# A change to a kernel

A Trainium2 kernel in raw Bass. Each change is traced through the code before it is run; then its result is given, and at the end why.

## The inputs

The reference program's inputs, by name, type and shape:

~~~text
x: float32 [8, 256, 256]
cond_2048: float32 [8, 512]
mask_BxSx1_fk1: float32 [8, 256, 1]
L0_cond_ln_g: float32 [256]
L0_cond_ln_b: float32 [256]
L0_cond_ada_w: float32 [768, 512]
L0_cond_ada_b: float32 [768]
L0_cond_in_proj_w: float32 [1024, 256]
L0_cond_conv_w: float32 [512, 4]
L0_cond_conv_b: float32 [512]
L0_cond_x_proj_w: float32 [96, 512]
L0_cond_dt_proj_w: float32 [512, 64]
L0_cond_dt_proj_b: float32 [512]
L0_cond_A_log: float32 [512, 16]
L0_cond_D_param: float32 [512]
L0_cond_out_proj_w: float32 [256, 512]
L1_cond_ln_w: float32 [256]
L1_cond_ln_b: float32 [256]
L1_cond_Wq: float32 [256, 256]
L1_cond_bq: float32 [256]
L1_cond_Wk: float32 [256, 256]
L1_cond_bk: float32 [256]
L1_cond_Wv: float32 [256, 256]
L1_cond_bv: float32 [256]
L1_cond_W_emb: float32 [512, 512]
L1_cond_b_emb: float32 [512]
L1_cond_ln2_w: float32 [256]
L1_cond_ln2_b: float32 [256]
L1_cond_W_out: float32 [256, 256]
L1_cond_b_out: float32 [256]
~~~

## The kernel

This version passes the check below. Parts that the changes do not touch are left out, as marked.

~~~python
from contextlib import ExitStack
import concourse.bass as bass
from concourse import mybir
F32 = mybir.dt.float32
BF16 = mybir.dt.bfloat16
ALU = mybir.AluOpType
ACT = mybir.ActivationFunctionType
AX = mybir.AxisListType
P = 128
NB, T, D, DI, N = 8, 256, 256, 512, 16
RANK, TAPS, HEADS = 64, 4, 8
DH = D // HEADS
KC = 512 // P
KD = D // P
DC = DI // P
TC = T // P
NQ = 4
UPC = N // NQ
U = DC * UPC
NU = NQ * T
EPS = 1e-5
BIG = 1e37
# ... lines 23 to 28 left out
LAST_B = NB - 1
NROW = (4 * D + NB * T) // P
COLS = {}
# ... lines 32 to 40 left out
def due(g, slot):
    b, at = divmod(g - slot, U)
    return b if at == 0 and 0 <= b < NB else None
# ... lines 44 to 53 left out
def due_by(g, slot, by):
    if g == U + slot + by:
        return 1
    b = due(g, slot)
    return None if b == 1 else b
# ... lines 59 to 63 left out
def build(nc, a, out):
    ctx = ExitStack()
    with ctx:
# ... lines 67 to 72 left out
        def sem(name):
            return ctx.enter_context(nc.semaphore(name))
# ... lines 75 to 100 left out
        u = sb("u", [P, 2, DC, T])
        zs = sb("zs", [P, 2, TC, DI])
        xdbl = sb("xdbl", [ONES_ROW + 1, T])
        conv = sb("conv", [P, DC, T])
        vln = conv
        dt, dtu = sb("dt", [P, 2, DC, T]), sb("dtu", [P, 2, DC, T])
        Br, Cr = sb("Br", [P, N, T]), sb("Cr", [P, N, T])
        hs = sb("hs", [P, DBUF, NQ, T])
        yg = sb("yg", [P, DC, T])
# ... lines 110 to 114 left out
        xh = sb("xh", [P, TC, D])
# ... lines 116 to 120 left out
        vm = sb("vm", [P, TC, D])
# ... lines 122 to 133 left out
        PX = ps("PX", [P, 2, T])
        PY = ps("PY", [P, 2, T])
        PZ = ps("PZ", [P, 2, T])
        staged = hs[:, 5:10].rearrange("p s n t -> p (s n t)")
        adaT = staged[:, 0:3 * KC * D].rearrange("p (k s e) -> p k s e", k=KC, s=3)
# ... lines 139 to 145 stand in the diff
        s_ld_w = sem("ld_w")
        s_ld_post = sem("ld_post")
        s_pool_const = sem("pool_const")
# ... lines 149 to 151 left out
        s_mod_mm = sem("mod_mm")
# ... lines 153 to 165 left out
        s_xhat_ready = sem("xhat_ready")
        s_xT_mm = sem("xT_mm")
        s_xn_ready = sem("xn_ready")
# ... lines 169 to 174 stand in the diff
        s_xdbl_ready = sem("xdbl_ready")
        s_bc_stored = sem("bc_stored")
        s_dt_mm = sem("dt_mm")
# ... lines 178 to 183 stand in the diff
        s_dt_ready = sem("dt_ready")
        s_da_ready = sem("da_ready")
        s_dbu_first = sem("dbu_first")
# ... lines 187 to 207 left out
        s_v_mm = sem("v_mm")
# ... lines 209 to 213 left out
        s_v_ready = sem("v_ready")
# ... lines 215 to 230 left out
        s_yh_ready = sem("yh_ready")
        s_yT_mm = sem("yT_mm")
# ... lines 233 to 236 left out
        b_loaded, c_loaded = [sem(f"b_loaded{q}") for q in range(UPC)], [sem(f"c_loaded{q}") for q in range(UPC)]
# ... lines 238 to 240 left out
        s_last_yg = sem("last_yg")
# ... lines 242 to 249 left out
        def pcol(name, lo=0, hi=None):
            s, e = COLS[name]
            return par[:, s + lo:(e if hi is None else s + hi)]
# ... lines 253 to 258 left out
        def z_bank(b):
            return ring[:, 0, 2:4, :] if b == LAST_B else PZ
        def v_bank(b):
            return ring[:, 1, 0:2, :] if b == LAST_B else PY
# ... lines 263 to 276 left out
        def _(sp):
# ... lines 278 to 282 left out
            def broadcast_b(b, q):
                if b >= 1:
                    sp.wait_ge(s_dbu_ready, U * b - UPC + q)
                sp.dma_start(Br[:, NQ * q:NQ * q + NQ],
                             bc_dram[b % 2, NQ * q:NQ * q + NQ].unsqueeze(0).to_broadcast([P, NQ, T])).then_inc(b_loaded[q], 16)
            def broadcast_c(b, q):
                if b >= 1:
                    last = U * b - UPC + q
# ... lines 291 to 297 left out
            def broadcast_bc(b):
# ... lines 299 to 301 left out
                if b == 0:
                    broadcast_b(b, 0)
                    for q in range(1, UPC):
                        broadcast_b(b, q)
                        broadcast_c(b, q - 1)
                    broadcast_c(b, UPC - 1)
                else:
                    for q in range(UPC):
                        broadcast_b(b, q)
                    for q in range(UPC):
# ... lines 312 to 319 left out
                sp.dma_start(out[b].rearrange("(c p) d -> p c d", p=P), fin[:, :, :]).then_inc(s_out_stored, 16)
            def load_seg(tile, src, seg, n, sem):
                sp.dma_start(tile, src[:, seg:seg + n].rearrange("(k p) e -> p k e", p=P)).then_inc(sem, 16)
# ... lines 323 to 330 stand in the diff
            sp.dma_start(wxp[:, :, :], a["xp_wT"].rearrange("(k p) e -> p k e", p=P)).then_inc(s_ld_w, 16)
            sp.dma_start(wdt[0:RANK, :], a["dt_wT"]).then_inc(s_ld_w, 16)
            sp.dma_start(wdt[ONES_ROW:ONES_ROW + 1, :], a["dt_b"].unsqueeze(0)).then_inc(s_ld_w, 16)
            load_x(1)
            sp.dma_start(gb8[:, :], a["ada_b"][2 * D:3 * D].unsqueeze(0).to_broadcast([NB, D])).then_inc(s_ld_emb, 16)
            load_seg(adaT[:, :, 2], a["ada_wT"], 2 * D, D, s_ld_emb)
            load_seg(embT[:, :, 0], a["W_emb"], 0, D, s_ld_emb)
            load_seg(embT[:, :, 1], a["W_emb"], D, D, s_ld_emb)
# ... lines 339 to 345 left out
            for at, n, lo in ((0, 4 * D, 0), (4 * D, NB * T, 4 * D // P)):
                sp.dma_start(rows_dram[:, at:at + n].rearrange("s (p k) -> p s k", p=P),
                             parts[:, :, lo:lo + n // P]).then_inc(s_split_stored, 16)
# ... lines 349 to 372 left out
        def _(pool):
# ... lines 374 to 386 left out
            def rstd(ready, b, mv, ve, rs, nb, ve_sem, rs_sem, nbp_sem):
                pool.wait_ge(ready, 2 * TC * (b + 1))
                nc.gpsimd.tensor_scalar(ve[:, :], mv[:, :, 1], EPS, None, ALU.add).then_inc(ve_sem, 1)
# ... lines 390 to 392 left out
                nc.gpsimd.tensor_tensor(nb[:, :], mv[:, :, 0], rs[:, :], ALU.mult).then_inc(nbp_sem, 1)
                pool.wait_ge(nbp_sem, b + 1)
                nc.gpsimd.tensor_scalar(nb[:, :], nb[:, :], -1.0, None, ALU.mult).then_inc(rs_sem, 1)
            def rstd0(b):
                if b >= 1:
                    pool.wait_ge(s_xhat_ready, TC * b)
                rstd(s_st0_ready, b, mv0, ve0, rs0, nb0, s_ve0_ready, s_rs0_ready, s_nbp0)
            def softplus_sum(b, h):
                pool.wait_ge(s_vln_ready, 2 * b + h + 1)
                half = slice(2 * h, 2 * h + 2)
                nc.gpsimd.tensor_tensor(dt[:, b % 2, half], dt[:, b % 2, half], vln[:, half], ALU.add).then_inc(
                    s_dt_sum, 1)
                pool.wait_ge(s_dt_sum, 2 * b + h + 1)
                nc.gpsimd.tensor_tensor(dtu[:, b % 2, half], dt[:, b % 2, half], u[:, b % 2, half],
                                        ALU.mult).then_inc(s_dtu_ready, 1)
                pool.wait_ge(s_dtu_ready, 2 * b + h + 1)
                nc.gpsimd.memset(dt[:, b % 2, half, 0:1], BIG).then_inc(s_dt_ready, 1)
# ... lines 410 to 414 left out
            def inputs_of(b, i):
                g, dc, q = U * b + i, i // UPC, i % UPC
# ... lines 417 to 422 stand in the diff
                    pool.wait_ge(s_emb_mm, 2)
                if dc == 0:
                    pool.wait_ge(b_loaded[q], 16 * (b + 1))
                if g >= DBUF:
                    pool.wait_ge(s_y_acc, sums_until(g - DBUF))
                nc.gpsimd.tensor_tensor(
                    hs[:, g % DBUF], dtu[:, b % 2, dc, :].unsqueeze(1).to_broadcast([P, NQ, T]),
                    Br[:, NQ * q:NQ * q + NQ, :], ALU.mult).then_inc(s_dbu_ready, 1)
            def states_times_c(b, i):
                g, q = U * b + i, i % UPC
                pool.wait_ge(s_scan_done, g + 1)
                if i < 2 * UPC:
                    pool.wait_ge(c_loaded[q], 16 * (b + 1))
                nc.gpsimd.tensor_tensor(hs[:, g % DBUF], hs[:, g % DBUF], Cr[:, NQ * q:NQ * q + NQ, :],
                                        ALU.mult).then_inc(s_hc_pool, 1)
            def residual(b):
                pool.wait_ge(s_gated, b + 1)
                nc.gpsimd.tensor_tensor(x1[:, b % 2], x1[:, b % 2], xg[:, b % XBUF], ALU.add).then_inc(s_x1_ready, 1)
# ... lines 441 to 444 left out
            def rstd2(b):
                if b >= 1:
                    pool.wait_ge(s_yh_ready, TC * b)
                rstd(s_st2_ready, b, mv2, ve2, rs2, nb2, s_ve2_ready, s_rs2_ready, s_nbp2)
            for g in range(FIRST, LAST):
                if 0 <= g < NB * U:
                    inputs_of(g // U, g % U)
                if 0 <= g - BEHIND < NB * U and by_pool(g - BEHIND):
                    states_times_c((g - BEHIND) // U, (g - BEHIND) % U)
                for slot, step in ((-17, rstd0), (-1, softplus_0), (3, softplus_1), (26, residual), (28, rstd1),
                                   (40, rstd2)):
                    b = due(g, slot)
                    if b is not None and not (b == LAST_B and slot > 20) and not (b == LAST_B - 1 and step is rstd2):
                        step(b)
            def last_rstd(c, mv, ve, rs, nb, st_sem, rs_sem):
# ... lines 460 to 462 left out
                nc.gpsimd.tensor_tensor(nb[:, c:c + 1], mv[:, c, 0:1], rs[:, c:c + 1], ALU.mult).then_inc(rs_sem, 1)
# ... lines 464 to 467 left out
            pool.wait_ge(s_yh_ready, TC * LAST_B)
# ... lines 469 to 471 left out
        def _(act):
            def setup():
                act.wait_ge(s_ld_par, 32)
                nc.scalar.activation(cT[:, :, :], cT[:, :, :], ACT.Silu).then_inc(s_sc_ready, 1)
                nc.scalar.activation(Aneg[:, :], pcol("A_log"), ACT.Exp).then_inc(s_aexp_ready, 1)
            def normalize(dst, src, rs, nb, ready, cs=range(TC)):
                for c in cs:
                    nc.scalar.activation(dst[:, c, :], src[:, c, :], ACT.Identity, bias=nb[:, c:c + 1],
                                         scale=rs[:, c:c + 1]).then_inc(ready, 1)
# ... lines 481 to 485 left out
            def modulated(b):
# ... lines 487 to 489 left out
                for k in range(KD):
                    nc.scalar.activation(xnT[:, k, :], PX[:, k, :], ACT.Identity, bias=m0b[:, k, b:b + 1],
                                         scale=m0s[:, k, b:b + 1]).then_inc(s_xn_ready, 1)
            def conv_last_tap(b, h):
                act.wait_ge(s_xz_mm, 4 * b + h + 1)
                if b >= 1:
                    act.wait_ge(s_dt_sum, 2 * b - 1 + h)
                for e in range(2):
                    dc = 2 * h + e
                    nc.scalar.activation(conv[:, dc, :], xz_bank(b, h)[:, e, :], ACT.Identity, bias=pcol("conv_b", dc, dc + 1),
                                         scale=pcol("conv_w", TAPS * dc + 3, TAPS * dc + 4)).then_inc(s_conv0_ready, 1)
            def copy_z(b):
# ... lines 502 to 504 left out
                if b >= 2:
                    act.wait_ge(s_ygT_ready, DC * (b - 1))
                nc.scalar.activation(zs[:, b % 2, 0, :], flat(xz_bank(b, 2)), ACT.Copy).then_inc(s_z_ready, 1)
            def silu_z_first(b):
                if b == 0:
                    act.wait_ge(s_xz_mm, 3)
                    nc.scalar.activation(zs[:, 0, 0, :], flat(PZ), ACT.Silu).then_inc(s_z_ready, 2)
                else:
                    act.wait_ge(s_z_ready, 3 * b + 1)
                    nc.scalar.activation(zs[:, b % 2, 0, :], zs[:, b % 2, 0, :], ACT.Silu).then_inc(s_z_ready, 1)
# ... lines 515 to 520 stand in the diff
                    act.wait_ge(s_uD_ready, DC * (b - 1))
                nc.scalar.activation(u[:, b % 2], conv[:, :, :], ACT.Silu).then_inc(s_u_ready, 1)
            def copy_xdbl(b):
                act.wait_ge(s_xp_mm, b + 1)
                if b >= 1:
                    act.wait_ge(s_bc_stored, 16 * b)
                nc.scalar.activation(xdbl[0:ONES_ROW, :], PX[0:ONES_ROW, 0, :], ACT.Copy).then_inc(s_xdbl_ready, 1)
# ... lines 528 to 533 stand in the diff
                nc.scalar.activation(dt[:, b % 2, half], PX[:, :, :], ACT.Relu).then_inc(s_vpos_ready, 1)
                act.wait_ge(s_u_ready, b + 1)
# ... lines 536 to 541 stand in the diff
                nc.scalar.activation(vln[:, half], vln[:, half], ACT.Exp, scale=-1.0).then_inc(s_vexp_ready, 1)
                act.wait_ge(s_vexp_ready, 2 * b + h + 1)
                nc.scalar.activation(vln[:, half], vln[:, half], ACT.Ln, bias=1.0).then_inc(s_vln_ready, 1)
            def skip_term(b, dc):
                if DC * b + dc >= 2:
                    act.wait_ge(s_uD_added, DC * b + dc - 1)
                nc.scalar.activation(uD[:, dc % 2, :], u[:, b % 2, dc, :], ACT.Copy,
# ... lines 549 to 555 stand in the diff
                if g >= 2:
                    if by_pool(g - 2):
                        act.wait_ge(s_scan_done, g - 1)
                    else:
                        act.wait_ge(s_hc_dve, dve_units(g - 1))
                for j in range(NQ):
                    c = N * dc + NQ * q + j
                    ins = nc.scalar.activation(ring[:, g % 2, j, :], dt[:, b % 2, dc, :], ACT.Exp,
                                               scale=Aneg[:, c:c + 1])
                ins.then_inc(s_da_ready, 1)
            def copy_yg(b):
                for h, bank in ((0, z_bank(b)), (1, y_bank(b))):
# ... lines 568 to 571 left out
            def normalize1(b):
                act.wait_ge(s_rs1_ready, 2 * b + 2)
                if b >= 1:
                    act.wait_ge(s_yT_mm, b)
                normalize(xh, x1[:, b % 2], rs1, nb1, s_xh_ready)
            def normalize2(b):
                act.wait_ge(s_rs2_ready, 2 * b + 2)
                act.wait_ge(s_x1T_mm, b + 1)
                normalize(xh, yq, rs2, nb2, s_yh_ready)
            def norm1(b):
# ... lines 582 to 584 left out
                for k in range(KD):
                    nc.scalar.activation(xT_of(b)[:, k, :], z_bank(b)[:, k, :], ACT.Identity, bias=pcol("ln1_b", k, k + 1),
                                         scale=pcol("ln1_w", k, k + 1)).then_inc(s_xT_ready, 1)
            def exp_q(b):
                act.wait_ge(s_qsub_ready, b + 1)
                nc.scalar.activation(qe[:, :, :], qe[:, :, :], ACT.Exp).then_inc(s_qe_ready, 1)
            def exp_k(b):
                act.wait_ge(s_kmax_ready, b + 1)
                for k in range(KD):
                    nc.scalar.activation(ke[:, k, :], k_bank(b)[:, k, :], ACT.Exp, bias=kmax[:, k:k + 1],
                                         accum_out=ksum[:, k:k + 1]).then_inc(s_ke_ready, 1)
            def mask_v(b):
                act.wait_ge(s_v_mm, b + 1)
                for c in range(TC):
                    nc.scalar.activation(vm[:, c, :], v_bank(b)[:, c, :], ACT.Copy,
                                         scale=pcol("mask", TC * b + c, TC * b + c + 1)).then_inc(s_v_ready, 1)
            def copy_qT(b):
                act.wait_ge(s_qT_mm, b + 1)
                nc.scalar.activation(qT[:, :, :], z_bank(b)[:, :, :], ACT.Copy).then_inc(s_qT_ready, 1)
# ... lines 604 to 606 left out
            def silu_h(b):
                act.wait_ge(s_yT_mm, b + 1)
                act.wait_ge(s_emb_ready, 1 + 3 * KD)
                for k in range(KD):
                    nc.scalar.activation(xT_of(b)[:, k, :], z_bank(b)[:, k, :], ACT.Silu, bias=m1b[:, k, b:b + 1],
                                         scale=m1s[:, k, b:b + 1]).then_inc(s_hT_ready, 1)
# ... lines 613 to 615 left out
            def last_normalize2(c):
                act.wait_ge(s_last_rs2, 2 * c + 2)
                act.wait_ge(s_x1T_mm, NB)
                normalize(xhat, yq, rs2, nb2, s_yh_ready, (c,))
            def last_yg(dcs, bank):
                n = len(dcs)
                act.wait_ge(s_last_yback, dcs[-1] + 1)
                act.wait_ge(s_out_mm, LAST_B)
                nc.scalar.activation(yg[:, dcs[0]:dcs[0] + n, :], bank[:, 0:n, :], ACT.Copy).then_inc(s_last_yg, n)
            def last_copy_kT():
                act.wait_ge(s_kT_mm, NB)
# ... lines 627 to 634 stand in the diff
                normalize2(LAST_B - 1)
# ... lines 636 to 642 stand in the diff
                last_normalize2(0)
                last_normalize2(1)
                silu_h(LAST_B)
            def conv_last_tap_0(b):
                conv_last_tap(b, 0)
            def conv_last_tap_1(b):
                conv_last_tap(b, 1)
            def softplus_parts_0(b):
                softplus_parts(b, 0)
            def softplus_parts_1(b):
                softplus_parts(b, 1)
            def silus(b):
# ... lines 655 to 663 stand in the diff
                    silu_h(b - 3)
                nc.scalar.preload_act_table_set("natural_log_exp_and_others")
            setup()
# ... lines 667 to 672 stand in the diff
                        skip_term(b, dc)
                if g == LAST_B * U + 14:
                    last_yg((2,), PX)
                for slot, step in ((-17, normalize0), (-16, modulated), (-15, conv_last_tap_0), (-14, conv_last_tap_1),
# ... lines 677 to 687 stand in the diff
                if (g + 9) % U == 0 and 0 <= (g + 9) // U < NB + 3:
                    silus((g + 9) // U)
            last_steps()
        @block.vector
        def _(dve):
# ... lines 693 to 704 left out
            def conv_taps(b, h):
                dve.wait_ge(s_conv0_ready, DC * b + 2 * h + 2)
                for s in range(1, TAPS):
                    for e in range(2):
                        dc = 2 * h + e
                        if s > 1:
                            dve.wait_ge(s_tap_done, 3 * DC * b + 6 * h + 2 * (s - 2) + e + 1)
                        w = pcol("conv_w", TAPS * dc + 3 - s, TAPS * dc + 4 - s)
# ... lines 713 to 727 stand in the diff
                dve.wait_ge(s_da_ready, g + 1)
                if g == 0:
                    dve.wait_ge(s_dbu_first, 1)
# ... lines 731 to 734 left out
                V.tensor_tensor_scan(driven if by_pool(g) else decays, decays, driven, 0.0, ALU.mult, ALU.add).then_inc(
# ... lines 736 to 739 left out
                if i < 2 * UPC:
                    dve.wait_ge(c_loaded[q], 16 * (b + 1))
                V.tensor_tensor(hs[:, g % DBUF], ring[:, g % 2], Cr[:, NQ * q:NQ * q + NQ, :], ALU.mult).then_inc(s_hc_dve, 1)
            def gate_y(b, dc):
                dve.wait_ge(s_y_acc, U * b + UPC * (dc + 1))
# ... lines 745 to 747 left out
                V.tensor_tensor(ygT[:, :, P * dc:P * dc + P], YT[:, :, :], zs[:, b % 2, :, P * dc:P * dc + P],
                                ALU.mult).then_inc(s_ygT_ready, 1)
            def gate_x(b):
# ... lines 751 to 754 left out
                V.tensor_tensor(x1[:, b % 2], PY[:, :, :], gate[:, b % 2, :].unsqueeze(1).to_broadcast([P, TC, D]),
                                ALU.mult).then_inc(s_gated, 1)
# ... lines 757 to 759 left out
            def max_qk(b):
# ... lines 761 to 769 left out
                if b < LAST_B:
                    dve.wait_ge(s_k_mm, b + 1)
                    V.tensor_reduce(kmax[:, :], PZ[:, :, :], AX.X, ALU.max, negate=True).then_inc(s_kmax_ready, 1)
                if b == LAST_B:
                    dve.wait_ge(s_yh_ready, TC * b)
# ... lines 775 to 781 left out
            def head_blocks(b):
                dve.wait_ge(s_att_mm, b + 1)
                dve.wait_ge(s_krec_ready, b + 1)
                for k in range(KD):
                    V.scalar_tensor_tensor(att[:, k, :], k_bank(b)[:, 0, P * k:P * k + P], rk[:, k:k + 1], blockmask[:, :],
                                           ALU.mult, ALU.mult).then_inc(s_att_ready, 1)
# ... lines 788 to 791 left out
            def normalize_q(b):
# ... lines 793 to 795 left out
                V.tensor_tensor(yq[:, :, :].rearrange("p c (h e) -> p (c h) e", h=HEADS),
                                PY[:, :, :].rearrange("p c (h e) -> p (c h) e", h=HEADS),
                                rq[:, :, :].rearrange("p c h -> p (c h)").unsqueeze(2).to_broadcast(
                                    [P, TC * HEADS, DH]), ALU.mult).then_inc(s_yq_ready, 1)
# ... lines 800 to 802 left out
            def finish(b):
# ... lines 804 to 806 left out
                V.tensor_tensor(fin[:, :, :], PY[:, :, :], x1[:, b % 2], ALU.add).then_inc(s_fin_ready, 1)
            def setup_rows():
                lo, n = COLS["bias_rows"][0], NROW
                V.tensor_scalar(par[:, lo + 4 * D // P:lo + n], par[:, lo + 4 * D // P:lo + n], -1.0, MASKED, ALU.add,
                                ALU.mult).then_inc(s_split_step, 1)
                dve.wait_ge(s_split_step, 1)
                V.tensor_copy(parts[:, 0, :], par[:, lo:lo + n]).then_inc(s_split_step, 1)
                dve.wait_ge(s_split_step, 2)
                V.tensor_tensor(rest[:, :], par[:, lo:lo + n], parts[:, 0, :], ALU.subtract).then_inc(s_split_step, 1)
# ... lines 816 to 821 left out
            def setup():
                dve.wait_ge(s_aexp_ready, 1)
                V.tensor_scalar(Aneg[:, :], Aneg[:, :], -1.0, -1e-30, ALU.mult, ALU.min).then_inc(s_aneg_ready, 1)
                setup_rows()
                dve.wait_ge(s_mod_mm, 1)
                pm = PX[:, 0, 0:2 * KD * NB].rearrange("p (j b) -> p j b", b=NB)
                V.tensor_tensor(mods[:, 0:2 * KD, :], pm, over_batches(pcol("ada_b")), ALU.add).then_inc(s_mod_ready, 1)
                dve.wait_ge(s_mod_ready, 1)
                for k in range(KD):
                    for dst, w in ((m0s, "ln_g"), (m0b, "ln_b")):
                        V.tensor_scalar(dst[:, k, :], mods[:, KD + k, :], 1.0, pcol(w, k, k + 1), ALU.add,
                                        ALU.mult).then_inc(s_mod_ready, 1)
                dve.wait_ge(s_mod_ready, 1 + 2 * KD)
                for k in range(KD):
                    V.tensor_tensor(m0b[:, k, :], m0b[:, k, :], mods[:, k, :], ALU.add).then_inc(s_m0_ready, 2)
            def setup_gate8():
                dve.wait_ge(s_emb_mm, 2)
                V.tensor_tensor(gate8[:, :], PZ[0:NB, 1, :], gb8[:, :], ALU.add).then_inc(s_gate8_ready, 1)
            def add_emb_bias():
                dve.wait_ge(s_emb_mm, 2)
                pm = PZ[:, 0, 0:2 * KD * NB].rearrange("p (j b) -> p j b", b=NB)
                V.tensor_tensor(mods[:, 2 * KD:4 * KD, :], pm, over_batches(pcol("emb_b")),
                                ALU.add).then_inc(s_emb_ready, 1)
                dve.wait_ge(s_emb_ready, 1)
                for k in range(KD):
                    for dst, w in ((m1s, "ln2_w"), (m1b, "ln2_b")):
                        V.tensor_scalar(dst[:, k, :], mods[:, 2 * KD + k, :], 1.0, pcol(w, k, k + 1), ALU.add,
                                        ALU.mult).then_inc(s_emb_ready, 1)
                dve.wait_ge(s_emb_ready, 1 + 2 * KD)
                for k in range(KD):
                    V.tensor_tensor(m1b[:, k, :], m1b[:, k, :], mods[:, 3 * KD + k, :], ALU.add).then_inc(s_emb_ready, 1)
            def last_moments(c, st, mv, ve, src, st_sem):
# ... lines 854 to 857 left out
                V.tensor_scalar(ve[:, c:c + 1], mv[:, c, 1:2], EPS, None, ALU.add).then_inc(st_sem, 1)
                V.tensor_scalar(mv[:, c, 0:1], mv[:, c, 0:1], -1.0, None, ALU.mult).then_inc(st_sem, 1)
            def last_x1(c):
# ... lines 861 to 866 left out
                V.tensor_tensor(x1[:, i, c], last_half(c), gate[:, i, :], ALU.mult).then_inc(s_gated, 1)
                dve.wait_ge(s_gated, LAST_B + c + 1)
                V.tensor_tensor(x1[:, i, c], x1[:, i, c], xg[:, b % XBUF, c], ALU.add).then_inc(s_last_added, 1)
                dve.wait_ge(s_last_added, c + 1)
                last_moments(c, st1, mv1, ve1, x1[:, i], s_last_st1)
            def last_y(c):
                b = LAST_B
                dve.wait_ge(s_y_mm, b + c + 1)
                if c == 0:
                    dve.wait_ge(s_qrec_ready, b + 1)
                    dve.wait_ge(s_qT_mm, b + 1)
                    dve.wait_ge(s_yh_ready, TC * LAST_B)
                V.tensor_tensor(yq[:, c, :].rearrange("p (h e) -> p h e", h=HEADS),
                                last_half(c).rearrange("p (h e) -> p h e", h=HEADS),
                                rq[:, c, :].unsqueeze(2).to_broadcast([P, HEADS, DH]), ALU.mult).then_inc(s_last_added, 1)
                dve.wait_ge(s_last_added, TC + c + 1)
                last_moments(c, st2, mv2, ve2, yq, s_last_st2)
            def last_finish(c):
                i = LAST_B % 2
                dve.wait_ge(s_o_mm, LAST_B + c + 1)
                V.tensor_tensor(x1[:, i, c], last_half(c), x1[:, i, c], ALU.add).then_inc(s_last_out, 1)
            def last_steps():
                gate_y(LAST_B, DC - 1)
                last_x1(0)
                last_x1(1)
                head_blocks(LAST_B - 1)
                normalize_q(LAST_B - 1)
# ... lines 894 to 899 stand in the diff
                finish(LAST_B - 1)
                last_finish(0)
                last_finish(1)
            def conv_taps_0(b):
                conv_taps(b, 0)
            def conv_taps_1(b):
                conv_taps(b, 1)
            for g in range(FIRST, NB * U):
                if g == 0:
# ... lines 909 to 914 stand in the diff
                        gate_y(b, dc)
# ... lines 916 to 922 stand in the diff
                    setup()
                for at, step in ((3, setup_gate8), (8, add_emb_bias)):
                    if g == at:
                        step()
            last_steps()
        @block.tensor
        def _(pe):
            M = nc.tensor.matmul
            def keep_on(n, first=False):
                for i in range(n):
                    M(spare, ones3[:, 0:P], ones3[:, :], start=first and i == 0, stop=False, skip_group_check=True)
            def transposes(dst, src):
                for k in range(2):
# ... lines 936 to 954 stand in the diff
                pe.wait_ge(s_z_ready, 3)
                pe.wait_ge(s_tap_done, 3 * DC)
                for k in range(KC):
                    ins = M(PZ[0:NB, 1, :], cT[:, k, :], adaT[:, k, 2], start=(k == 0), stop=(k == KC - 1))
                ins.then_inc(s_emb_mm, 1)
                pm = PZ[:, 0, 0:2 * KD * NB].rearrange("p (j b) -> p j b", b=NB)
                setup_mods(pm, embT, 0).then_inc(s_emb_mm, 1)
            def transpose_x(b):
# ... lines 963 to 966 left out
                if b >= 1:
                    pe.wait_ge(s_vabs_ready, 2 * b)
                transposes(PX, xhat).then_inc(s_xT_mm, 1)
                if b == 0:
                    keep_on(8)
            def in_proj(b, h):
# ... lines 973 to 979 left out
                elif h == 0:
                    pass
                elif b == 1:
                    if h >= 2:
                        pe.wait_ge(s_tap_done, 3 * DC * b + 6 * (h - 1))
                elif h <= 2:
                    pe.wait_ge(s_tap_done, 3 * DC * b + 6 * h)
                else:
                    pe.wait_ge(s_z_ready, 3 * b + 1)
                if h < 2:
                    for e in range(2):
                        lo = P * (2 * h + e)
                        for k in range(KD):
                            ins = M(xz_bank(b, h)[:, e, :], win[:, k, lo:lo + P], xnT[:, k, :], start=(k == 0),
# ... lines 994 to 1000 left out
                if b == 0 and h == 3:
                    keep_on(12)
# ... lines 1003 to 1013 stand in the diff
            def dt_proj(b, h):
                if h == 0:
                    pe.wait_ge(s_xdbl_ready, b + 1)
                else:
                    pe.wait_ge(s_vabs_ready, 2 * b + 1)
                for e in range(2):
                    lo = P * (2 * h + e)
                    ins = M(PX[:, e, :], wdt[:, lo:lo + P], xdbl[:, :], start=True, stop=True)
                ins.then_inc(s_dt_mm, 1)
                if b == 0:
                    keep_on(8)
            def sum_states(b, i):
                g, dc, q = U * b + i, i // UPC, i % UPC
# ... lines 1027 to 1030 left out
                if q == 0:
                    pe.wait_ge(s_uD_ready, DC * b + dc + 1)
                    if DC * b + dc >= 1:
                        pe.wait_ge(s_ygT_ready, DC * b + dc)
# ... lines 1035 to 1038 left out
                for j in range(NQ):
                    for c in range(TC):
                        ins = M(YT[:, c, :], hs[:, g % DBUF, j, P * c:P * c + P], ident[:, :], is_transpose=True,
                                start=False, stop=(q == UPC - 1 and j == NQ - 1 and c == TC - 1),
                                skip_group_check=True)
                ins.then_inc(s_y_acc, 1)
            def transpose_back(b):
                pe.wait_ge(s_ygT_ready, DC * (b + 1))
# ... lines 1047 to 1049 left out
                elif b < LAST_B:
# ... lines 1051 to 1053 left out
                for h, bank in ((0, z_bank(b)), (1, y_bank(b))):
# ... lines 1055 to 1058 left out
            def out_proj(b):
                if b == 0:
                    pe.wait_ge(s_ld_post, 16 * 6)
                    pe.wait_ge(s_rows_ready, 48)
                pe.wait_ge(s_yg_ready, 2 * (b + 1))
                for c in range(TC):
                    ins = out_half(PY[:, c, :], c)
                ins.then_inc(s_out_mm, 1)
            def last_back(dcs, bank, until):
                pe.wait_ge(s_ygT_ready, DC * LAST_B + until)
# ... lines 1069 to 1081 left out
            def out_half(dst, c):
                for k in range(DC):
                    ins = M(dst, yg[:, k, P * c:P * c + P], wo[:, k, :], start=(k == 0), stop=(k == DC - 1))
                return ins
            def transpose_x1(b):
# ... lines 1087 to 1090 left out
                transposes(PZ, xh).then_inc(s_x1T_mm, 1)
# ... lines 1092 to 1104 left out
            def q_and_k(b):
# ... lines 1106 to 1110 left out
                for h in range(KD):
                    M(PZ[:, h, :], rows3[:, D + P * h:D + P * h + P], ones3[:, :], start=True, stop=False)
                    for k in range(KD):
                        M(PZ[:, h, :], wqkvo[:, 1, k, P * h:P * h + P], xT[:, k, :], start=False, stop=False)
                    ins = M(PZ[:, h, :], ones3[:, 0:P], rows3[:, 4 * D + T * b:4 * D + T * b + T], start=False, stop=True)
                ins.then_inc(s_k_mm, 1)
            def v_rows(b):
                pe.wait_ge(s_qsub_ready, b + 1)
                rows(PY, 2, b).then_inc(s_v_mm, 1)
            def transpose_qk(b):
# ... lines 1121 to 1126 stand in the diff
                for c in range(TC):
                    for h in range(KD):
                        lo = HEADS * c + HEADS // KD * h
                        ins = M(v_bank(b)[:, 0, lo:lo + HEADS // KD] if b == LAST_B else PZ[:, 1, lo:lo + HEADS // KD], qT[:, h, P * c:P * c + P], blockmask[:, 0::DH], start=True,
                                stop=True)
                return ins
            def k_times_v(b):
# ... lines 1134 to 1137 left out
                for h in range(KD):
                    for c in range(TC):
                        ins = M(k_bank(b)[:, 0, P * h:P * h + P], kT[:, c, P * h:P * h + P], vm[:, c, P * h:P * h + P],
                                start=(c == 0), stop=(c == TC - 1))
                ins.then_inc(s_att_mm, 1)
            def q_times_att(b):
                pe.wait_ge(s_att_ready, KD * (b + 1))
                for c in range(TC):
                    for h in range(KD):
                        ins = M(PY[:, c, P * h:P * h + P], qT[:, h, P * c:P * c + P], att[:, h, :], start=True,
                                stop=True)
                ins.then_inc(s_y_mm, 1)
            def transpose_y(b):
                pe.wait_ge(s_yh_ready, TC * (b + 1))
                if b + 1 < LAST_B:
                    pe.wait_ge(s_yg_ready, 2 * b + 3)
                transposes(PZ, xh).then_inc(s_yT_mm, 1)
# ... lines 1155 to 1161 left out
                    ins = nc.tensor.transpose(dst[:, k, P * c:P * c + P], src[:, c, P * k:P * k + P], ident[:, :])
                return ins
            def last_steps():
# ... lines 1165 to 1170 stand in the diff
                k_times_v(b - 1)
                for h in range(KD):
                    M(k[:, h, :], rows3[:, D + P * h:D + P * h + P], ones3[:, :], start=True, stop=False, skip_group_check=True)
# ... lines 1174 to 1184 stand in the diff
                bias_rows(y, 0)
                keep_on(4)
                for j in range(KD):
# ... lines 1188 to 1196 left out
                transposes(PX, ke).then_inc(s_kT_mm, 1)
                for c in range(TC):
                    ins = half_rows(v[:, c, :], 2, b, c)
                ins.then_inc(s_v_mm, 1)
                pe.wait_ge(s_qe_ready, NB)
                transposes(z, qe).then_inc(s_qT_mm, 1)
                pe.wait_ge(s_v_ready, TC * NB)
# ... lines 1204 to 1216 stand in the diff
                turn_half(z, xhat, 0)
                pe.wait_ge(s_yh_ready, TC * b + 2)
                turn_half(z, xhat, 1).then_inc(s_yT_mm, 1)
                for c in range(TC):
                    M(last_half(c), ones3[:, 0:P], rows3[:, 3 * D:4 * D], start=True, stop=False, skip_group_check=True)
                keep_on(6)
# ... lines 1223 to 1229 left out
            def in_proj_0(b):
                in_proj(b, 0)
            def in_proj_1(b):
                in_proj(b, 1)
            def in_proj_2(b):
                in_proj(b, 2)
            def in_proj_3(b):
                in_proj(b, 3)
            def dt_proj_0(b):
                dt_proj(b, 0)
            def dt_proj_1(b):
# ... lines 1241 to 1246 stand in the diff
                        sum_states(summed_after(g) // U, summed_after(g) % U)
# ... lines 1248 to 1259 stand in the diff
                    pe.wait_ge(s_vabs_ready, 2 * NB)
                    last_back((0, 1), PX, 2)
                if g == LAST_B * U + 14:
# ... lines 1263 to 1266 left out
def kernel(x, cond_2048, mask_BxSx1_fk1, L0_cond_ln_g, L0_cond_ln_b, L0_cond_ada_w, L0_cond_ada_b, L0_cond_in_proj_w,
# ... lines 1268 to 1286 left out
    arrays = {
        "x": x, "cT": np.asarray(cond_2048).T, "par": par, "ident": np.eye(P, dtype=np.float32),
        "blockmask": (heads[:, None] == heads[None, :]).astype(np.float32), "ada_wT": np.asarray(L0_cond_ada_w).T,
# ... lines 1290 to 1301 left out
~~~

## The check

Each version is built for the chip and then run in the instruction-level simulator with its race detector on. The run must end, and the outputs must be finite and agree with the reference within bounds. A version can fail by a data race, a semaphore race, a deadlock, NaN or inf, wrong values, a read of memory that it has not written, or a refusal by the build. The simulator fills memory that was never written with NaN and refuses most reads of bytes that still belong to an earlier tile.

## Change 1, to the kernel above

~~~diff
--- before.py
+++ after.py
@@ -139,7 +139,7 @@
         embT = staged[:, 3 * KC * D:5 * KC * D].rearrange("p (k s e) -> p k s e", k=KC, s=2)
         s_ld_par = sem("ld_par")
         s_ld_ident = sem("ld_ident")
-        s_ld_ada = sem("ld_ada")
+        s_ld_ada = [sem(f"ld_ada{i}") for i in range(2)]
         s_ld_emb = sem("ld_emb")
         s_ld_win2 = sem("ld_win2")
         s_ld_win = sem("ld_win")
@@ -169,6 +169,7 @@
         s_xz_mm = sem("xz_mm")
         s_conv0_ready = sem("conv0_ready")
         s_tap_done = sem("tap_done")
+        s_u_first = sem("u_first")
         s_u_ready = sem("u_ready")
         s_z_ready = sem("z_ready")
         s_xp_mm = sem("xp_mm")
@@ -178,6 +179,12 @@
         s_vpos_ready = sem("vpos_ready")
         s_vabs_ready = sem("vabs_ready")
         s_vexp_ready = sem("vexp_ready")
+        s_first_abs = sem("first_abs")
+        s_first_exp = sem("first_exp")
+        s_first_vln = sem("first_vln")
+        s_first_sum = sem("first_sum")
+        s_first_dtu = sem("first_dtu")
+        s_first_dt = sem("first_dt")
         s_vln_ready = sem("vln_ready")
         s_dt_sum = sem("dt_sum")
         s_dtu_ready = sem("dtu_ready")
@@ -323,8 +330,8 @@
             sp.dma_start(cT[:, :, :], a["cT"].rearrange("(k p) b -> p k b", p=P)).then_inc(s_ld_par, 16)
             sp.dma_start(par[:, :], a["par"]).then_inc(s_ld_par, 16)
             load_x(0)
-            load_seg(adaT[:, :, 0], a["ada_wT"], 0, D, s_ld_ada)
-            load_seg(adaT[:, :, 1], a["ada_wT"], D, D, s_ld_ada)
+            load_seg(adaT[:, :, 0], a["ada_wT"], 0, D, s_ld_ada[0])
+            load_seg(adaT[:, :, 1], a["ada_wT"], D, D, s_ld_ada[1])
             sp.dma_start(ident[:, :], a["ident"]).then_inc(s_ld_ident, 16)
             load_seg(win[:, :, 0:DI], a["in_wT"], 0, DI, s_ld_win)
             load_seg(win[:, :, DI:2 * DI], a["in_wT"], DI, DI, s_ld_win2)
@@ -417,6 +424,9 @@
                 if g == 0:
                     return
                 if g == 1:
+                    pool.wait_ge(s_first_dtu, 1)
+                    pool.wait_ge(s_first_dt, 1)
+                if g == UPC:
                     pool.wait_ge(s_dtu_ready, 1)
                     pool.wait_ge(s_dt_ready, 1)
                 if g == 5:
@@ -515,6 +525,10 @@
             def silu_z_second(b):
                 act.wait_ge(s_xz_mm, 4 * b + 4)
                 nc.scalar.activation(zs[:, b % 2, 1, :], flat(xz_bank(b, 3)), ACT.Silu).then_inc(s_z_ready, 1)
+            def silu_u_half(h):
+                act.wait_ge(s_tap_done, 6 * (h + 1))
+                half = slice(2 * h, 2 * h + 2)
+                nc.scalar.activation(u[:, 0, half], conv[:, half], ACT.Silu).then_inc((s_u_first, s_u_ready)[h], 1)
             def silu_u(b):
                 act.wait_ge(s_tap_done, 3 * DC * (b + 1))
                 if b >= 2:
@@ -528,6 +542,9 @@
             def softplus_parts(b, h):
                 half = slice(2 * h, 2 * h + 2)
                 act.wait_ge(s_dt_mm, 2 * b + h + 1)
+                if (b, h) == (0, 0):
+                    softplus_first()
+                    return
                 if b >= 2:
                     act.wait_ge(s_da_ready, U * (b - 1))
                     act.wait_ge(s_dtu_ready, 2 * (b - 1))
@@ -536,6 +553,21 @@
                 nc.scalar.activation(vln[:, half], PX[:, :, :], ACT.Abs).then_inc(s_vabs_ready, 1)
                 if (b, h) != (0, 1):
                     softplus_log(b, h)
+            def softplus_first():
+                act.wait_ge(s_u_ready, 1)
+                nc.scalar.activation(dt[:, 0, 0], PX[:, 0, :], ACT.Relu)
+                nc.scalar.activation(vln[:, 0], PX[:, 0, :], ACT.Abs).then_inc(s_first_abs, 1)
+                act.wait_ge(s_first_abs, 1)
+                nc.scalar.activation(vln[:, 0], vln[:, 0], ACT.Exp, scale=-1.0).then_inc(s_first_exp, 1)
+                act.wait_ge(s_first_exp, 1)
+                nc.scalar.activation(vln[:, 0], vln[:, 0], ACT.Ln, bias=1.0).then_inc(s_first_vln, 1)
+                nc.scalar.activation(dt[:, 0, 1], PX[:, 1, :], ACT.Relu).then_inc(s_vpos_ready, 1)
+                nc.scalar.activation(vln[:, 1], PX[:, 1, :], ACT.Abs).then_inc(s_vabs_ready, 1)
+            def softplus_second():
+                act.wait_ge(s_vabs_ready, 1)
+                nc.scalar.activation(vln[:, 1], vln[:, 1], ACT.Exp, scale=-1.0).then_inc(s_vexp_ready, 1)
+                act.wait_ge(s_vexp_ready, 1)
+                nc.scalar.activation(vln[:, 1], vln[:, 1], ACT.Ln, bias=1.0).then_inc(s_vln_ready, 1)
             def softplus_log(b, h):
                 half = slice(2 * h, 2 * h + 2)
                 act.wait_ge(s_vabs_ready, 2 * b + h + 1)
@@ -549,7 +581,11 @@
                                      scale=pcol("D_par", dc, dc + 1)).then_inc(s_uD_ready, 1)
             def decays(b, i):
                 g, dc, q = U * b + i, i // UPC, i % UPC
-                if i % (U // 2) == 0:
+                if g == 0:
+                    act.wait_ge(s_first_dt, 1)
+                elif g == UPC:
+                    act.wait_ge(s_dt_ready, 1)
+                elif i % (U // 2) == 0:
                     act.wait_ge(s_dt_ready, 2 * b + i // (U // 2) + 1)
                 if g == 0:
                     act.wait_ge(s_aneg_ready, 1)
@@ -627,8 +663,8 @@
                 nc.scalar.activation(kT[:, :, :], PX[:, :, :], ACT.Copy).then_inc(s_kT_ready, 1)
             def last_steps():
                 copy_qT(LAST_B - 1)
+                last_yg((3,), z_bank(LAST_B))
                 copy_kT(LAST_B - 1)
-                last_yg((3,), z_bank(LAST_B))
                 last_normalize1(0)
                 last_normalize1(1)
                 norm1(LAST_B)
@@ -636,7 +672,6 @@
                 exp_k(LAST_B)
                 last_copy_kT()
                 exp_q(LAST_B)
-                mask_v(LAST_B)
                 copy_qT(LAST_B)
                 nc.scalar.preload_act_table_set("silu_and_others")
                 silu_h(LAST_B - 1)
@@ -655,9 +690,11 @@
                 if b < NB:
                     silu_z_first(b)
                 if b == 0:
-                    silu_u(b)
+                    silu_u_half(0)
                 if b < NB:
                     silu_z_second(b)
+                if b == 0:
+                    silu_u_half(1)
                 if 1 <= b < NB:
                     silu_u(b)
                 if b >= 3:
@@ -667,6 +704,10 @@
             for g in range(FIRST, NB * U):
                 if 0 <= g < NB * U:
                     decays(g // U, g % U)
+                if g == 0:
+                    softplus_parts(0, 1)
+                if g == 1:
+                    softplus_second()
                 for dc in range(DC):
                     b = due(g, UPC * dc - 2)
                     if b is not None:
@@ -677,11 +718,13 @@
                                    (-11, copy_z), (-6, copy_xdbl), (-5, softplus_parts_0), (-3, softplus_parts_1),
                                    (19, copy_yg), (25, normalize1), (26, norm1), (30, exp_q), (30, exp_k), (31, mask_v), (32, copy_qT),
                                    (33, copy_kT), (38, normalize2)):
-                    late = 1 if step in (conv_last_tap_0, conv_last_tap_1) else 0
+                    late = 2 if step in (conv_last_tap_0, conv_last_tap_1) else 1 if step is modulated else 0
                     b = due_soon(g, slot) if step is normalize0 else due_by(g, slot, late)
+                    if (b, step) == (0, softplus_parts_1):
+                        continue
                     if b is not None:
                         step(b)
-                if g == 1:
+                if g == 2:
                     softplus_log(0, 1)
                 if g == LAST_B * U + 13:
                     last_yg((0, 1), PX)
@@ -713,15 +756,22 @@
                         V.scalar_tensor_tensor(conv[:, dc, s:], xz_bank(b, h)[:, e, 0:T - s], w, conv[:, dc, s:], ALU.mult,
                                                ALU.add).then_inc(s_tap_done, 1)
             def first_inputs():
-                dve.wait_ge(s_vln_ready, 1)
-                V.tensor_tensor(dt[:, 0, 0:2], dt[:, 0, 0:2], vln[:, 0:2], ALU.add).then_inc(s_dt_sum, 1)
-                dve.wait_ge(s_dt_sum, 1)
-                V.tensor_tensor(dtu[:, 0, 0:2], dt[:, 0, 0:2], u[:, 0, 0:2], ALU.mult).then_inc(s_dtu_ready, 1)
-                dve.wait_ge(s_dtu_ready, 1)
-                V.memset(dt[:, 0, 0:2, 0:1], BIG).then_inc(s_dt_ready, 1)
+                dve.wait_ge(s_first_vln, 1)
+                V.tensor_tensor(dt[:, 0, 0], dt[:, 0, 0], vln[:, 0], ALU.add).then_inc(s_first_sum, 1)
+                dve.wait_ge(s_first_sum, 1)
+                V.tensor_tensor(dtu[:, 0, 0], dt[:, 0, 0], u[:, 0, 0], ALU.mult).then_inc(s_first_dtu, 1)
+                dve.wait_ge(s_first_dtu, 1)
+                V.memset(dt[:, 0, 0, 0:1], BIG).then_inc(s_first_dt, 1)
                 dve.wait_ge(b_loaded[0], 16)
                 V.tensor_tensor(hs[:, 0], dtu[:, 0, 0, :].unsqueeze(1).to_broadcast([P, NQ, T]), Br[:, 0:NQ, :],
                                 ALU.mult).then_inc(s_dbu_first, 1)
+            def second_inputs():
+                dve.wait_ge(s_vln_ready, 1)
+                V.tensor_tensor(dt[:, 0, 1], dt[:, 0, 1], vln[:, 1], ALU.add).then_inc(s_dt_sum, 1)
+                dve.wait_ge(s_dt_sum, 1)
+                V.tensor_tensor(dtu[:, 0, 1], dt[:, 0, 1], u[:, 0, 1], ALU.mult).then_inc(s_dtu_ready, 1)
+                dve.wait_ge(s_dtu_ready, 1)
+                V.memset(dt[:, 0, 1, 0:1], BIG).then_inc(s_dt_ready, 1)
             def scan_unit(b, i):
                 g = U * b + i
                 q = i % UPC
@@ -894,6 +944,10 @@
                 stats2(LAST_B - 1)
                 max_qk(LAST_B)
                 sum_k(LAST_B)
+                dve.wait_ge(s_v_mm, NB)
+                for c in range(TC):
+                    V.tensor_scalar(vm[:, c, :], v_bank(LAST_B)[:, c, :], pcol("mask", TC * LAST_B + c, TC * LAST_B + c + 1), None,
+                                    ALU.mult).then_inc(s_v_ready, 1)
                 head_blocks(LAST_B)
                 last_y(0)
                 last_y(1)
@@ -909,6 +963,8 @@
                     first_inputs()
                 if 0 <= g < NB * U:
                     scan_unit(g // U, g % U)
+                if g == 1:
+                    second_inputs()
                 for dc in range(DC):
                     b = due(g, UPC * (dc + 1))
                     if b is not None:
@@ -916,7 +972,7 @@
                 for slot, step in ((-25, stats0), (-16, conv_taps_0), (-14, conv_taps_1), (21, gate_x),
                                    (22, stats1), (27, max_qk), (30, sum_k), (32, head_blocks), (33, normalize_q),
                                    (34, stats2), (40, finish)):
-                    b = due_by(g, slot, 2 if step in (conv_taps_0, conv_taps_1) else 0)
+                    b = due_by(g, slot, 3 if step in (conv_taps_0, conv_taps_1) else 0)
                     if b is not None:
                         step(b)
                 if g == -21:
@@ -936,19 +992,20 @@
                     for c in range(2):
                         ins = nc.tensor.transpose(dst[:, k, P * c:P * c + P], src[:, c, P * k:P * k + P], ident[:, :])
                 return ins
-            def setup_mods(pm, w, lo):
+            def setup_mods(pm, w, lo, loads=None):
                 for j in range(2 * KD):
+                    if loads and j % KD == 0:
+                        pe.wait_ge(loads[j // KD], 16)
                     for k in range(KC):
                         ins = M(pm[:, j, :], w[:, k, lo + j // KD, P * (j % KD):P * (j % KD) + P], cT[:, k, :],
                                 start=(k == 0), stop=(k == KC - 1))
                 return ins
             def setup_ada():
                 pe.wait_ge(s_pool_const, 4)
-                keep_on(40, True)
+                keep_on(32, True)
                 pe.wait_ge(s_sc_ready, 1)
-                pe.wait_ge(s_ld_ada, 32)
                 pm = PX[:, 0, 0:2 * KD * NB].rearrange("p (j b) -> p j b", b=NB)
-                setup_mods(pm, adaT, 0).then_inc(s_mod_mm, 1)
+                setup_mods(pm, adaT, 0, s_ld_ada).then_inc(s_mod_mm, 1)
                 keep_on(4)
             def setup_emb():
                 pe.wait_ge(s_ld_emb, 64)
@@ -1003,11 +1060,15 @@
             def x_proj(b):
                 if b >= 1:
                     pe.wait_ge(s_z_ready, 3 * b + 3)
-                pe.wait_ge(s_u_ready, b + 1)
                 if b == 0:
                     pe.wait_ge(s_ld_w, 48)
                     pe.wait_ge(s_pool_const, 8)
+                    pe.wait_ge(s_u_first, 1)
+                else:
+                    pe.wait_ge(s_u_ready, b + 1)
                 for k in range(DC):
+                    if (b, k) == (0, DC // 2):
+                        pe.wait_ge(s_u_ready, 1)
                     ins = M(PX[0:RANK + 2 * N, 0, :], wxp[:, k, :], u[:, b % 2, k, :], start=(k == 0),
                             stop=(k == DC - 1))
                 ins.then_inc(s_xp_mm, 1)
@@ -1121,6 +1182,9 @@
                 pe.wait_ge(s_qe_ready, b + 1)
                 pe.wait_ge(s_ke_ready, KD * (b + 1))
                 transposes(PZ, qe).then_inc(s_qT_mm, 1)
+                if b < LAST_B - 1:
+                    transpose_k(b)
+            def transpose_k(b):
                 pe.wait_ge(s_v_ready, TC * (b + 1))
                 transposes(PY, ke).then_inc(s_kT_mm, 1)
             def head_sums(b):
@@ -1165,6 +1229,7 @@
                 b = LAST_B
                 y, z, v, k = y_bank(b), z_bank(b), v_bank(b), k_bank(b)
                 last_back((3,), z, DC)
+                transpose_k(b - 1)
                 pe.wait_ge(s_last_yg, DC)
                 for c in range(TC):
                     out_part(c, (3,)).then_inc(s_out_mm, 1)
@@ -1174,11 +1239,11 @@
                     M(k[:, h, :], ones3[:, 0:P], rows3[:, 4 * D + T * b:4 * D + T * b + T], start=False, stop=False,
                       skip_group_check=True)
                 bias_rows(v, 2)
-                q_times_att(b - 1)
-                keep_on(10)
+                keep_on(3)
                 pe.wait_ge(s_xh_ready, TC * b + 1)
                 turn_half(z, xhat, 0)
-                keep_on(3)
+                q_times_att(b - 1)
+                keep_on(2)
                 pe.wait_ge(s_xh_ready, TC * b + 2)
                 turn_half(z, xhat, 1).then_inc(s_x1T_mm, 1)
                 pe.wait_ge(s_gated, NB)
@@ -1204,13 +1269,13 @@
                 k_times_v(b)
                 pe.wait_ge(s_qT_ready, NB)
                 head_sums(b).then_inc(s_last_heads, 1)
-                pe.wait_ge(s_yh_ready, TC * b)
-                transposes(PZ, xh).then_inc(s_yT_mm, 1)
                 pe.wait_ge(s_att_ready, KD * NB)
                 for c in range(TC):
                     for h in range(KD):
                         ins = M(last_half(c)[:, P * h:P * h + P], qT[:, h, P * c:P * c + P], att[:, h, :], start=True, stop=True)
                     ins.then_inc(s_y_mm, 1)
+                pe.wait_ge(s_yh_ready, TC * b)
+                transposes(PZ, xh).then_inc(s_yT_mm, 1)
                 output(b - 1)
                 keep_on(4)
                 pe.wait_ge(s_yh_ready, TC * b + 1)
@@ -1241,6 +1306,9 @@
                 dt_proj(b, 1)
             setup_ada()
             for g in range(FIRST, NB * U):
+                b = due(g, 19)
+                if b is not None:
+                    out_proj(b)
                 if 0 <= g < NB * U and not by_pool(g):
                     sum_states(g // U, g % U)
                     if summed_after(g) is not None:
@@ -1248,12 +1316,12 @@
                 if g == LAST_B * U + 12:
                     pe.wait_ge(s_last_yg, 2)
                     last_back((2,), PX, 3)
-                for slot, step in ((17, transpose_back), (19, out_proj), (-19, transpose_x), (-18, in_proj_0), (-16, in_proj_1), (-14, in_proj_2),
+                for slot, step in ((17, transpose_back), (-19, transpose_x), (-18, in_proj_0), (-16, in_proj_1), (-14, in_proj_2),
                                    (-13, in_proj_3), (39, output), (-9, x_proj), (-8, dt_proj_0), (-6, dt_proj_1),
                                    (23, transpose_x1), (24, q_and_k),
                                    (28, v_rows), (29, transpose_qk), (31, k_times_v), (31, q_times_att),
                                    (35, transpose_y)):
-                    b = due_by(g, slot, -2 if step is in_proj_1 else 1 if step is in_proj_2 else 2 if step is in_proj_3 else 0)
+                    b = due_by(g, slot, -2 if step is in_proj_1 else 2 if step in (in_proj_2, in_proj_3) else 0)
                     if b is not None and not (b == LAST_B - 1 and step in (k_times_v, q_times_att)):
                         step(b)
                 if g == LAST_B * U + 10:
~~~

### Trace

1. Hunks in order.
- `s_ld_ada` becomes two semaphores.
- New semaphores: `s_u_first` and six `s_first_*`.
- Pool's wait for `s_dtu_ready`/`s_dt_ready` 1 moves from g == 1 to g == UPC. At g == 1 it waits for `s_first_dtu` and `s_first_dt`.
- ACT: `silu_u_half`, `softplus_first`, `softplus_second`, new gates in `decays`, tail reorder of `last_yg`/`copy_kT`, `mask_v(LAST_B)` removed, later slots for batch 1.
- DVE: `first_inputs` covers dc 0 and `second_inputs` covers dc 1. Mask multiplies for the last batch write `vm` and raise `s_v_ready`. Taps are one unit later.
- PE: split ada waits, split `x_proj` waits, `transpose_k`, reordered last steps, `out_proj` before `sum_states`, `in_proj_2` later by one.

2. Constants: UPC = 16/4 = 4, DC = 4, U = 16, TC = KD = 2.
Ada loads: `setup_mods(pm, adaT, 0, s_ld_ada)` waits for `loads[0]` at j = 0 and `loads[1]` at j = 2. Index `lo + j // KD` selects segment 0 for j 0,1 and segment 1 for j 2,3. Each semaphore gets exactly 16, and each segment is waited for before its first read.

3. Split of u. `silu_u_half(0)` waits for `s_tap_done` 6 and writes u[:,0,0:2]. Half 1 waits for 12 and writes 2:4. `x_proj(0)` reads k = 0,1 after `s_u_first` 1 and k = 2,3 after `s_u_ready` 1. `s_u_ready` still rises once per batch. Both halves have a writer before their reader.

4. `softplus_first`. vln is conv, so does Abs into vln[:,0] destroy conv before Silu reads it? `act.wait_ge(s_u_ready, 1)` stands in front, and that increment ends the second half's Silu; ACT is strict FIFO. PX is read four times, and only the last read raises `s_vabs_ready` to 1. `dt_proj(0,1)` waits for `2 * b + 1` = 1 before it writes PX again, so the bank is free. dc 0 reaches DVE through `s_first_vln`, and the earlier Relu into dt[:,0,0] lies before it in ACT's FIFO.

5. Does ACT's new order deadlock? At g = 0, `decays` waits for `s_first_dt`, which `first_inputs` raises without unit 0. Then `softplus_parts(0,1)` waits for `s_dt_mm` 2, from PE at g = -6, which needs only `s_vabs_ready` 1. At PE g = -3, `transpose_x(1)` waits for `s_vabs_ready` 2, raised by ACT at g = 0.
`in_proj(1,0)` at PE g = -2 needs batch 1's modulation, now ACT g = 1. ACT g = 0,1 needs no `sum_states`, so PE is only held. At g = 4 `in_proj_2(1)` needs tap count 12 + 6 = 18, raised by DVE at g = 3 after ACT's `conv_last_tap_0(1)` at g = 3. `in_proj_3(1)` needs `s_z_ready` or tap 24, DVE g = 5; correction: b == 1 takes the tap branch, 12 + 6*2 = 24. No cycle is seen.

6. Shared counters of the softplus. `s_vexp_ready` and `s_vln_ready` reach 1 by `softplus_second` (ACT g = 1) and 2 by `softplus_log(0,1)` (ACT g = 2), one engine, in order.
`s_dt_sum` has two incrementers: DVE `second_inputs` takes it 0 to 1, and Pool `softplus_sum(0,1)` takes it to 2. Is Pool's increment ordered after DVE's?
Pool's step has slot 3, so it runs at g = 3. It waits for `s_vln_ready` 2, then issues the add with `.then_inc(s_dt_sum, 1)`. Before the change Pool at g == 1 had waited for `s_dtu_ready` 1 and `s_dt_ready` 1, which come after DVE's `s_dt_sum`. Now that wait stands at g == UPC = 4, after the slot-3 step. At g = 1 Pool waits only for the dc 0 semaphores.

7. Other paths that could order it. `s_vln_ready` 2 comes from ACT g = 2. ACT before it waited in `decays(0,2)` for unit 0 only (`s_scan_done` 1 or `s_hc_dve`), and for its own `s_vabs_ready`/`s_vexp_ready`. None needs `second_inputs`, which DVE issues after `scan_unit` of unit 1.
Pool's `inputs_of(0,2)` and (0,3) wait for `b_loaded[2]`, `b_loaded[3]`, which SP raises for batch 0 with no DVE wait in the helper. `states_times_c(g - BEHIND)` waits for `s_scan_done`; only a wait for unit 2 or later (value 3 or more) would lie behind `second_inputs` in DVE's FIFO. That needs BEHIND of at most 1 and unit 2 or 3 on Pool. BEHIND and `by_pool` are in left-out lines, so that path is not shown. The bodies of `softplus_0`/`softplus_1` are left out too.

8. Consequence on printed lines. ACT can finish `softplus_log(0,1)` while DVE is still inside unit 1's scan. Pool then adds dt[:,0,2:4] and raises `s_dt_sum` to 1. DVE's `dve.wait_ge(s_dt_sum, 1)` in `second_inputs` can pass on Pool's increment, before its own add of dt[:,0,1] lands; the VectorE page says DRAIN does not make such a same-engine read safe without the semaphore. ACT's `conv_last_tap(1,0)` at g = 3 also waits for `s_dt_sum` 2*1-1+0 = 1, and may pass before vln[:,0:2] has been read. A wait that two unordered increments can meet.
`s_dtu_ready` is different: Pool raises it only after `s_dt_sum` 2, but DVE's `wait_ge(s_dtu_ready, 1)` can still be met by Pool's multiply, since only DVE's add is required first.

9. Tail, `s_v_ready`. ACT raised it for batches 0 to 6 and DVE now raises the last two. DVE waits for `s_v_mm` NB; PE issues that after `transpose_k(b - 1)`, which waited for `TC * 7` = 14. The increments are ordered. `vm` is overwritten after `k_times_v(6)`, an earlier PE instruction than the last `s_v_mm`. The operand is PSUM to SBUF with a [P,1] scalar, legal on VectorE. `head_sums` writes the v bank only after `s_v_ready` 16.

10. Tail, PE and ACT. `last_back((3,), z)` precedes `transpose_k(6)`, and ACT's `last_yg((3,))` precedes `copy_kT(6)`: same order on both. `q_times_att(6)` waits for `head_blocks(6)`, which DVE reaches after both `last_x1`, fed by out matmuls already issued. The last y matmuls now precede `transposes(PZ, xh)`; their `s_att_ready` 16 needs neither `s_yT_mm` nor `silu_h(6)`. No cycle.

11. `out_proj` at slot 19 before `sum_states`: `s_yg_ready` comes from ACT at the same g after `decays(g)`, which needs scan g-2 and no sum of unit g. For b = 7 the slot is 131, out of the loop, as before.

12. Weighing. The tail, PSUM reuse and queue orders close. The fault left is step 8: the guard that ordered Pool's `s_dt_sum` increment after DVE's moved past its use. It depends on `BEHIND` and `by_pool` not restoring the order, so it is likely and not certain. If both increments happen to be ordered, the version should pass. The forecast is a semaphore race in batch 0, at `s_dt_sum`, ahead of any wrong data.

Verdict before the run: it fails with a semaphore race (chance of passing: 39 in 100).

### Result

The version failed with a semaphore race.

~~~text
SemaphoreRace: DVE (I-2429) waits for semaphore $150 dt_sum >= 1, which can be met by DVE (I-2427) (incremented it to 1) and also by Pool (I-318) (incremented it to 2): on hardware the wait may pass after either.
~~~

## Trying a fix

Steps 6 and 8 found it: Pool's `s_dt_sum` increment to 2 (I-318) is unordered with DVE's I-2427 and its wait I-2429. Pool must first wait for `second_inputs`. Moving its `g == UPC` guard to g = 3, before `softplus_1`, also orders the `s_dtu_ready` and `s_dt_ready` increments.

~~~diff
--- before.py
+++ after.py
@@ -427,5 +427,5 @@
                     pool.wait_ge(s_first_dtu, 1)
                     pool.wait_ge(s_first_dt, 1)
-                if g == UPC:
+                if g == UPC - 1:
                     pool.wait_ge(s_dtu_ready, 1)
                     pool.wait_ge(s_dt_ready, 1)
~~~

Pool runs `inputs_of(0, 3)` before slot 3, so DVE's three steps on dc 1 are complete before Pool raises any of their counters. They need unit 1's inputs, already issued by Pool, and ACT's work up to g = 1, so no cycle is seen. Unit 4 still has its guard. Counts and space do not change. The risk left is a second fault in the reordered tail or in left-out lines, hidden by the first message. Chance of passing: 84 in 100.

The patched version passed the check.

The run confirms that with Pool's two waits at g = 3 the check passes; the patched version was not run on a chip. The patch cures the fault: Pool's increments now follow DVE's `second_inputs`. It gives up a little overlap, since the waits also stand in front of unit 3's product, which reads only dc 0. The head of `softplus_sum` for `(0, 1)` would spare that product the wait.

## Why change 1 failed

The deciding rule, which the message applies: an increment that a wait for at least a count did not count is safe when it is ordered after the wait, or after the increments that the wait counted. Before the change Pool's waits at g == 1 supplied that order.

A chip can be harmed, because the engines run unsynchronized: with Pool early, DVE's multiply may read dt[:,0,1] before its add has landed. That corruption is not run.

The trace in hindsight. The forecast was right, by the right cause. Steps 6 and 8 decided it and hold.
Step 7 left `BEHIND`, `by_pool` and the bodies of `softplus_0`/`softplus_1` open as left-out lines; the result settles that none of them orders Pool behind DVE. Step 8's early pass of ACT's wait for 1, and its `s_dtu_ready` doubt, are not named by the message; the patched version has neither, since Pool waits for `s_dtu_ready` 1 and `s_dt_ready` 1 first.

To carry over. When work on a shared counter is split between two engines and a guard wait is moved to a later loop trip, compare the new trip with the slot of every step that increments that counter; here g = 4 came after slot 3.
